# A change to a kernel

A Trainium2 kernel in raw Bass. Each change is traced through the code before it is run; then its result is given, and at the end why.

## The inputs

From the reference program:

~~~python
kernel_name = 'mk_adj_resnorm_d2_adj_r2_974245'
_drawn_inputs = setup_inputs
def setup_inputs(seed: int=0):
    np.random.seed(seed)
    _w = jnp.asarray
    def _rec_inputs():
        import jax
        import jax.numpy as jnp
        _gk = jax.random.key(seed)
        x = -0.0005207 + 1.001 * jax.random.normal(jax.random.fold_in(_gk, 1), (8192, 128), jnp.float32)
        _a = jax.random.bernoulli(jax.random.fold_in(_gk, 2), 0.000244141, (8192, 8192))
        _a = jnp.logical_or(_a, jnp.eye(8192, dtype=bool))
        _af = _a.astype(jnp.float32)
        _af = _af * jax.random.uniform(jax.random.fold_in(_gk, 3), (8192, 8192), jnp.float32, 0.05, 1)
        adj = _af
        return (x, adj)
    x, adj = _rec_inputs()
    def _L0_gnn_setup():
        import jax, jax.numpy as jnp
        import numpy as np
        ALPHA = 0.1
        N, F = (8192, 128)
        key = jax.random.key(seed)
        k1, k2, k3 = jax.random.split(key, 3)
        x = jax.random.normal(k1, (N, F), dtype=jnp.float32)
        adj = jax.random.uniform(k2, (N, N), dtype=jnp.float32)
        h = jax.random.normal(k3, (N, F), dtype=jnp.float32)
        return {'x': x, 'adj': adj, 'h': h}
    _L0_gnn_all = _L0_gnn_setup()
    _L0_gnn_in = {k: v for k, v in _L0_gnn_all.items() if k in ('h',)}
    del _L0_gnn_all
    def _L1_gnn_setup():
        import jax, jax.numpy as jnp
        import numpy as np
        N = 6144
        F_IN = 128
        F_OUT = 128
        key = jax.random.key(seed)
        k1, k2, k3, k4, k5, k6, k7 = jax.random.split(key, 7)
        stdv = 1.0 / np.sqrt(F_OUT)
        return {'feats': jax.random.normal(k1, (N, F_IN), dtype=jnp.float32), 'node_adj': jax.random.normal(k2, (N, N), dtype=jnp.float32), 'edge_adj': jax.random.normal(k3, (N, N), dtype=jnp.float32), 'node_weight': jax.random.uniform(k4, (2 * F_IN, F_OUT), dtype=jnp.float32, minval=-stdv, maxval=stdv), 'node_bias': jax.random.uniform(k5, (F_OUT,), dtype=jnp.float32, minval=-stdv, maxval=stdv), 'edge_weight': jax.random.uniform(k6, (F_IN, F_OUT), dtype=jnp.float32, minval=-stdv, maxval=stdv), 'edge_bias': jax.random.uniform(k7, (F_OUT,), dtype=jnp.float32, minval=-stdv, maxval=stdv)}
    _L1_gnn_all = _L1_gnn_setup()
    _L1_gnn_in = {k: v for k, v in _L1_gnn_all.items() if k in ('node_weight', 'node_bias', 'edge_weight', 'edge_bias')}
    del _L1_gnn_all
    return {'x': x, 'adj': adj, 'L0_gnn_h': _L0_gnn_in['h'], 'L1_gnn_node_weight': _L1_gnn_in['node_weight'], 'L1_gnn_node_bias': _L1_gnn_in['node_bias'], 'L1_gnn_edge_weight': _L1_gnn_in['edge_weight'], 'L1_gnn_edge_bias': _L1_gnn_in['edge_bias']}
def setup_inputs(seed=0):
    import zlib
    import numpy as np
    out = dict(_drawn_inputs(seed))
    spreads = {}
    factors = {}
    for name, (base, spread) in spreads.items():
        noise = np.random.default_rng([zlib.crc32(name.encode()), seed]).standard_normal(out[name].shape)
        drawn = base * np.exp(spread * noise) if base else spread * noise
        out[name] = jnp.asarray(drawn.astype(out[name].dtype))
    for name, factor in factors.items():
        out[name] = (out[name] * factor).astype(out[name].dtype)
    return out
~~~

## The kernel

This version passes the check below. Parts that the changes do not touch are left out, as marked.

~~~python
import concourse.bass as bass
from concourse import mybir
from contextlib import ExitStack
def two_layer_graph_kernel(nc, x, adj, h, wn, bn, we, be, out, x1_rows):
    fp32, bf16, fp16 = mybir.dt.float32, mybir.dt.bfloat16, mybir.dt.float16
    i32, u32 = mybir.dt.int32, mybir.dt.uint32
    ALU = mybir.AluOpType
    ACT = mybir.ActivationFunctionType
    AX = mybir.AxisListType
    P = 128
    N, F = x.shape
    ALPHA, EPS = 0.1, 1e-5
    TILES = N // P
    RING = 4
    LAST = TILES // RING
    SEG = 64
    SEGS = N // SEG
    K1 = 16
    K2 = 8
    BLOCKS = 3
    ITEMS = BLOCKS * P
    PARTS = 4
    PW = N // PARTS
    LIFT = 2.0 ** 20
    LARGE = 3.0e38
    SEG_ROW, SEG_NO = range(2)
    FIELDS = 6
    COLUMN, ROW, VALUE = range(3)
    CW = 512
    CB = CW // P
    SLOTS = 4
    TURNS = N // CW // SLOTS
    x_blocks = x.rearrange("(b p) f -> p b f", p=P)
    h_blocks = h.rearrange("(b p) f -> p b f", p=P)
    x1_blocks = x1_rows.rearrange("(b p) f -> p b f", p=P)
    out_blocks = out.rearrange("(b p) f -> p b f", p=P)
    adj_tiles = adj.rearrange("(t p) c -> p t c", p=P)
    adj_segments = adj.rearrange("r (g c) -> (r g) c", c=SEG)
    adj_chunks = adj.rearrange("(t p) (u s c) -> p t u s c", p=P, s=SLOTS, c=CW)
    ctx = ExitStack()
    with ctx:
        def sb(name, shape, dt=fp32):
            return ctx.enter_context(nc.sbuf_tensor(name, shape, dt))
        def pair(name, shape, dt=fp32):
            return [sb(f"{name}{i}", shape, dt) for i in range(2)]
        def ring(name, shape, dt=fp32):
            return [sb(f"{name}{s}", shape, dt) for s in range(RING)]
        def sem(name):
            return ctx.enter_context(nc.semaphore(name))
        ident = sb("ident", [P, P])
        ones = sb("ones", [P, P])
        before = sb("before", [P, P])
        place_no = sb("place_no", [P, K1 + ITEMS], fp16)
        row_no = sb("row_no", [P, P])
        seg_no = sb("seg_no", [P, SEGS])
# ... lines 56 to 59 left out
        A = pair("adj", [P, N])
# ... lines 61 to 85 left out
        held3 = pair("held3_", [P, BLOCKS, K2])
        left = pair("left", [P, BLOCKS, K2])
        entry2 = pair("entry2_", [P, BLOCKS, K2, FIELDS], bf16)
        place2 = pair("place2_", [P, BLOCKS, K2 + ITEMS], bf16)
        rec2 = pair("rec2_", [P, BLOCKS, FIELDS])
        edge = pair("edge", [P, BLOCKS, 3])
        edge_col = ring("edge_col", [P, BLOCKS], u32)
        edges = sb("edges", [P, TILES, BLOCKS, 3])
        columns = sb("columns", [P, TILES, BLOCKS], u32)
        diag_val = sb("diag_val", [P, TILES, 1])
        diag_pos = sb("diag_pos", [P, TILES, 1])
        deg = sb("deg", [P, TILES, 1])
        cnt = sb("cnt", [P, TILES, BLOCKS])
        largest = sb("largest", [P, TILES, 1])
        ends1 = sb("ends1", [P, TILES, 1])
        ends2 = sb("ends2", [P, TILES, BLOCKS])
        least = sb("least", [P, TILES, 1])
        G = ring("gathered", [P, BLOCKS, F])
        pick = pair("pick", [P, BLOCKS + 1, 2, P])
        X1 = sb("X1", [P, TILES, F])
        xt = ring("xt", [P, F])
        ht = ring("ht", [P, F])
        r = pair("r", [P, F])
        node = pair("node", [P, F])
        stats = pair("stats", [P, 6])
        mv = pair("mv", [P, 2])
        std = pair("std", [P, 1])
        rstd = pair("rstd", [P, 1])
        sumsT2 = [A[i][:, 0:2 * P].rearrange("p (a i) -> p a i", a=2) for i in range(2)]
        x1_tile = [A[i][:, 4 * P:5 * P] for i in range(2)]
        bad = sb("bad", [P, 8])
        bad_any = sb("bad_any", [P, 1])
        verdict = sb("verdict", [1, 1], i32)
        bank = [ctx.enter_context(nc.psum_tensor(f"bank{i}", [P, 512], fp32)) for i in range(8)]
# ... lines 120 to 125 left out
        proj2 = bank[4:6]
        judged = bank[0]
        wait_carrier = sem("wait_carrier")
        const_ready = sem("const_ready")
        weights_landed = sem("weights_landed")
# ... lines 131 to 135 left out
        x1_landed = sem("x1_landed")
        out_landed = sem("out_landed")
        (diag_apart, diag_ready, converted, folded, top_ready, counts1_ready, entry1_ready, place1_ready,
         packed1_ready, rec1_ready, seg_index_ready, edges_found, counts2_ready, entry2_ready, place2_ready,
         packed2_ready, rec2_ready, edge_ready, pick_ready, acc_ready, var_ready, std_ready, x1_ready) = [
            sem(n) for n in
            ("diag_apart", "diag_ready", "converted", "folded", "top_ready", "counts1_ready", "entry1_ready",
             "place1_ready", "packed1_ready", "rec1_ready", "seg_index_ready", "edges_found", "counts2_ready",
             "entry2_ready", "place2_ready", "packed2_ready", "rec2_ready", "edge_ready", "pick_ready",
             "acc_ready", "var_ready", "std_ready", "x1_ready")]
        (diag_step, fold_step, base_step_done, index_step, entry2_step, edge_step,
         scan_step, found_step, norm_step, scale_step) = [
            sem(n) for n in
            ("diag_step", "fold_step", "base_step_done", "index_step", "entry2_step", "edge_step",
             "scan_step", "found_step", "norm_step", "scale_step")]
        (edge_col2_ready, x1_tile_ready, pick2_ready, sums2_ready, sumsT2_ready, proj2_ready, node_ready, var2_ready,
         std2_ready, result_ready, norm2_step, scale2_step) = [
            sem(n) for n in
            ("edge_col2_ready", "x1_tile_ready", "pick2_ready", "sums2_ready", "sumsT2_ready", "proj2_ready", "node_ready",
             "var2_ready", "std2_ready", "result_ready", "norm2_step", "scale2_step")]
        columns_ready = sem("columns_ready")
        verdict_step = sem("verdict_step")
        bad_ready = sem("bad_ready")
        judged_ready = sem("judged_ready")
        verdict_ready = sem("verdict_ready")
        def need(eng, s, value):
            if not isinstance(value, int) or value > 0:
                eng.wait_ge(s, value)
        def hold(eng, s, value):
            if not isinstance(value, int) or value > 0:
                eng.wait_ge(s, value)
                eng.sem_inc(wait_carrier, 1)
        def of(turn, j, lag):
            t = turn * RING + (j - lag)
            if isinstance(t, int) and not 0 <= t < TILES:
                return None
            return t, (j - lag) % RING, turn + (j - lag) // RING
        def steps(eng, step, lag):
            for j in range(2 * RING):
                step(j // RING, j % RING)
            with eng.Fori(2, LAST) as turn:
                for j in range(RING):
                    step(turn, j)
            for j in range(lag):
                step(LAST + j // RING, j % RING)
# ... lines 181 to 194 left out
                 "node_ready", "var_ready", "std_ready", "tile_done", "step"]
        S = {l: {n: sem(f"general_{n}_{l}") for n in names} for l in (1, 2)}
# ... lines 197 to 199 left out
        def _(sp):
            def loads(turn, j):
                if now := of(turn, j, 0):
                    t, s, _ = now
                    i = s % 2
                    for q in range(PARTS):
                        hold(sp, converted, t * PARTS + (q + 1 - 2 * PARTS))
                        sp.dma_start(A[i][:, q * PW:(q + 1) * PW], adj_tiles[:, t, q * PW:(q + 1) * PW])\
                            .then_inc(adj_landed[i][q], 16)
                if now := of(turn, j, 3):
                    t, s, _ = now
                    hold(sp, var_ready, t - (RING - 1))
                    sp.dma_start(xt[s][:, :], x_blocks[:, t, :]).then_inc(rows_landed[s], 16)
                    sp.dma_start(ht[s][:, :], h_blocks[:, t, :]).then_inc(rows_landed[s], 16)
            steps(sp, loads, 3)
            sp.dma_start(Wn, wn.rearrange("(a p) f -> p a f", p=P)).then_inc(weights_landed, 16)
            sp.dma_start(We, we).then_inc(weights_landed, 16)
            sp.dma_start(bn_row, bn.rearrange("(a f) -> a f", a=1)).then_inc(weights_landed, 16)
            sp.dma_start(be_row, be.rearrange("(a f) -> a f", a=1)).then_inc(weights_landed, 16)
            half = TILES - 8
            sp.wait_ge(x1_ready, half)
            sp.dma_start(x1_blocks[:, 0:half, :], X1[:, 0:half, :]).then_inc(x1_landed, 16)
            sp.wait_ge(x1_ready, TILES)
            sp.dma_start(x1_blocks[:, half:TILES, :], X1[:, half:TILES, :]).then_inc(x1_landed, 16)
            with sp.Fori(0, TILES) as t:
                hold(sp, result_ready, t + 1)
                sp.dma_start(out_blocks[:, t, :], X1[:, t, :]).then_inc(out_landed, 16)
            sp.wait_ge(out_landed, 16 * TILES)
            sp.wait_ge(verdict_ready, 1)
            general = sp.value_load(verdict[0:1, 0:1], min_val=0, max_val=1)
            with sp.If(general > 0):
                sp.dma_start(gX, x_blocks).then_inc(g_blocks_landed, 16)
                sp.dma_start(gH, h_blocks).then_inc(g_blocks_landed, 16)
                for l in (1, 2):
                    if l == 2:
                        sp.wait_ge(S[1]["chunk_transposed"], CHUNK0 + TILES * TURNS * SLOTS)
# ... lines 236 to 246 left out
        def _(pool):
# ... lines 248 to 251 left out
            pool.memset(eps[:, :], EPS).then_inc(const_ready, 1)
            pool.memset(base[:, 0:1], float(-SEGS - 1)).then_inc(const_ready, 1)
            pool.memset(base[:, 1:2], float(SEG - 1)).then_inc(const_ready, 1)
            pool.memset(base_step[:, 0:1], float(P * SEGS)).then_inc(const_ready, 1)
            pool.memset(base_step[:, 1:2], float(P)).then_inc(const_ready, 1)
            for to, first, across in ((place_no, -K1, 0), (row_no, 1, 0), (seg_no, 1, 0)):
                pool.iota(to[:, :], [[1, to.shape[1]]], base=first, channel_multiplier=across,
# ... lines 259 to 267 left out
            def apart(t, s, own):
                i = s % 2
                for q in range(PARTS):
                    hold(pool, adj_landed[i][q], own * 32 + (s // 2 * 16 + 16))
                hold(pool, diag_ready, t - 1)
                own_block = A[i][:, :].rearrange("p (b c) -> p b c", c=P)[:, t, :]
                gp.tensor_tensor(diag[i][:, :], own_block, ident[:, :], ALU.mult).then_inc(diag_step, 1)
                hold(pool, diag_step, t + 1)
                gp.tensor_tensor(own_block, own_block, diag[i][:, :], ALU.subtract).then_inc(diag_apart, 1)
            def segment_entries(t, i):
                hold(pool, top_ready, t + 1)
                hold(pool, packed1_ready, t - 1)
                gp.tensor_tensor(entry1[i][:, :, SEG_ROW], my_row[:, :], held[i][:, :], ALU.mult)
                gp.tensor_copy(entry1[i][:, :, SEG_NO], top[i][:, :]).then_inc(entry1_ready, 1)
            def segment_gather(t, i, s):
# ... lines 283 to 292 left out
                gp.tensor_tensor(own_col[i][:, :], own_col[i][:, :], rec1[i][:, :, SEG_ROW], ALU.add)
                gp.tensor_tensor(base[:, :], base[:, :], base_step[:, :], ALU.add).then_inc(base_step_done, 1)
                hold(pool, index_step, 3 * t + 2)
                gp.tensor_scalar(seg_index[i][:, :], seg_at[i][:, :], 0.0, None, ALU.max).then_inc(index_step, 1)
                hold(pool, index_step, 3 * t + 3)
                for b in range(BLOCKS):
# ... lines 299 to 302 left out
            def edge_gather(t, i, s):
                hold(pool, rec2_ready, t + 1)
                q, e = rec2[i], edge[i]
                gp.tensor_scalar(e[:, :, COLUMN], q[:, :, 1], float(SEG), float(-SEG), ALU.mult, ALU.add)
                gp.tensor_tensor(e[:, :, VALUE], q[:, :, 3], q[:, :, 4], ALU.add).then_inc(edge_step, 1)
                gp.tensor_copy(e[:, :, ROW], q[:, :, 0])
                hold(pool, edge_step, 2 * t + 1)
                gp.tensor_tensor(e[:, :, COLUMN], e[:, :, COLUMN], q[:, :, 2], ALU.add)
                gp.tensor_tensor(e[:, :, VALUE], e[:, :, VALUE], q[:, :, 5], ALU.add).then_inc(edge_step, 1)
                hold(pool, acc_ready, t - (RING - 1))
                hold(pool, edge_step, 2 * t + 2)
                gp.tensor_copy(edges[:, t, :, :], e[:, :, :])
                gp.tensor_scalar(edge_col[s][:, :], e[:, :, COLUMN], 0.0, None, ALU.max).then_inc(edge_ready, 1)
                hold(pool, edge_ready, t + 1)
                for b in range(BLOCKS):
# ... lines 318 to 321 left out
            def layer1(turn, j):
                if now := of(turn, j, -1):
                    apart(*now)
                if now := of(turn, j, 1):
                    segment_gather(now[0], now[1] % 2, now[1])
                if now := of(turn, j, 3):
                    edge_gather(now[0], now[1] % 2, now[1])
                if now := of(turn, j, 0):
                    segment_entries(now[0], now[1] % 2)
# ... lines 331 to 338 left out
            pool.wait_ge(edge_ready, TILES)
            gp.tensor_scalar(columns[:, :, :], edges[:, :, :, COLUMN], 0.0, None, ALU.max).then_inc(columns_ready, 1)
            pool.wait_ge(columns_ready, 1)
            def next_columns(t, s):
                hold(pool, sums2_ready, t - (RING - 1))
                gp.tensor_copy(edge_col[s][:, :], columns[:, t, :]).then_inc(edge_col2_ready, 1)
            def layer2(turn, j):
                if now := of(turn, j, -1):
                    next_columns(*now[:2])
                t, s, _ = of(turn, j, 0)
                hold(pool, sums2_ready, t - (RING - 1))
                hold(pool, edge_col2_ready, t + 1)
                for b in range(BLOCKS):
                    gp.indirect_dma_start(
                        out=G[s][:, b, :], out_offset=None, in_=x1_rows,
                        in_offset=bass.IndirectOffsetOnAxis(ap=edge_col[s][:, b:b + 1], axis=0),
                        bounds_check=N - 1, oob_is_err=False).then_inc(gathered2[s], 16)
            pool.wait_ge(acc_ready, TILES)
            next_columns(0, 0)
            pool.wait_ge(x1_landed, 32)
            for j in range(2 * RING):
                layer2(j // RING, j % RING)
            with pool.Fori(2, LAST - 1) as turn:
                for j in range(RING):
                    layer2(turn, j)
            for j in range(RING):
                layer2(LAST - 1, j)
        @block.tensor
        def _(pe):
            pe.wait_ge(const_ready, 14)
            def segments_before(t, s):
                i = s % 2
                need(pe, top_ready, t + 1)
                nc.tensor.matmul(counts[i][:, 0:1], before[:, :], deg[:, t, :], start=True, stop=True)\
                    .then_inc(counts1_ready, 1)
            def edges_before(t, s):
                i = s % 2
                need(pe, edges_found, t + 1)
                nc.tensor.matmul(edge_counts[i], before[:, :], cnt[:, t, :], start=True, stop=False)
                for b in range(1, BLOCKS):
                    last = nc.tensor.matmul(edge_counts[i][:, b:BLOCKS], ones[:, :], cnt[:, t, 0:BLOCKS - b],
                                            start=False, stop=(b == BLOCKS - 1))
                last.then_inc(counts2_ready, 1)
            def segment_list(t, s):
                i = s % 2
                need(pe, place1_ready, t + 1)
                need(pe, entry1_ready, t + 1)
                need(pe, rec1_ready, t - 1)
                for b in range(BLOCKS):
                    for k in range(K1):
                        at = K1 - k + b * P
                        last = nc.tensor.matmul(packed1[i][:, 2 * b:2 * b + 2], place1[i][:, at:at + P],
                                                entry1[i][:, k, :], start=(k == 0), stop=(k == K1 - 1))
                last.then_inc(packed1_ready, 1)
# ... lines 393 to 406 left out
            def row_sums(t, s, own):
                i = s % 2
                need(pe, gathered[s], own * (16 * BLOCKS) + 16 * BLOCKS)
                need(pe, pick_ready, t + 1)
                need(pe, rows_landed[s], own * 32 + 32)
                need(pe, var_ready, t - 1)
                for b in range(BLOCKS):
                    nc.tensor.matmul(acc1[i][:, 0:F], pick[i][:, b, 1, :], G[s][:, b, :],
                                     start=(b == 0), stop=False)
                nc.tensor.matmul(acc1[i][:, 0:F], pick[i][:, BLOCKS, 1, :], xt[s][:, :], start=False, stop=True)\
                    .then_inc(acc_ready, 1)
            def layer1(turn, j):
                if now := of(turn, j, 4):
                    row_sums(*now)
                if now := of(turn, j, 0):
                    segments_before(*now[:2])
                if now := of(turn, j, 2):
                    edges_before(*now[:2])
                if now := of(turn, j, 0):
                    segment_list(*now[:2])
                if now := of(turn, j, 2):
                    edge_list(*now[:2])
            steps(pe, layer1, 4)
            pe.wait_ge(weights_landed, 64)
            def layer2(turn, j):
                if now := of(turn, j, 0):
                    t, s, own = now
                    i = s % 2
                    need(pe, gathered2[s], own * (16 * BLOCKS) + 16 * BLOCKS)
                    need(pe, x1_tile_ready, t + 1)
                    need(pe, pick2_ready, t + 1)
                    need(pe, sumsT2_ready, t - 1)
                    for b in range(BLOCKS):
                        nc.tensor.matmul(sums2[i][:, 0:2 * P], G[s][:, b, :], pick[i][:, b, :, :],
                                         start=(b == 0), stop=False)
                    nc.tensor.matmul(sums2[i][:, 0:2 * P], x1_tile[i], pick[i][:, BLOCKS, :, :],
                                     start=False, stop=True).then_inc(sums2_ready, 1)
                if now := of(turn, j, 1):
                    t, s, _ = now
                    i = s % 2
                    need(pe, sumsT2_ready, t + 1)
                    need(pe, var2_ready, t - 1)
                    node, edge_out = proj2[i][:, 0:F], proj2[i][:, F:2 * F]
                    nc.tensor.matmul(node, sumsT2[i][:, 0, :], Wn[:, 0, :], start=True, stop=False)
                    nc.tensor.matmul(node, ones[0:1, :], bn_row, start=False, stop=True)
                    nc.tensor.matmul(edge_out, sumsT2[i][:, 1, :], We, start=True, stop=False)
                    nc.tensor.matmul(edge_out, ident[:, :], X1[:, t, :], start=False, stop=False)
                    nc.tensor.matmul(edge_out, ones[0:1, :], be_row, start=False, stop=True)\
                        .then_inc(proj2_ready, 1)
            steps(pe, layer2, 1)
            pe.wait_ge(bad_ready, 1)
            nc.tensor.matmul(judged[:, 0:1], ones[:, :], bad_any[:, :], start=True, stop=True).then_inc(judged_ready, 1)
            pe.wait_ge(verdict_ready, 1)
            general = pe.value_load(verdict[0:1, 0:1], min_val=0, max_val=1)
            with pe.If(general > 0):
                pe.wait_ge(g_blocks_landed, 32)
                pe.wait_ge(zero_ready, 1)
                for l in (1, 2):
# ... lines 465 to 468 left out
                    def transposes(n, s, u_turn):
                        pe.wait_ge(chunk_landed[l][s], 16 * u_turn + 16)
                        pe.wait_ge(q["adjT_ready"], n + (ADJT0 - 1))
                        for b in range(CB):
                            last = nc.tensor.transpose(tp[s % 2][:, b * P:(b + 1) * P],
                                                       chunk[s][:, b * P:(b + 1) * P], ident[:, :])
                        last.then_inc(q["chunk_transposed"], 1)
                    def products(n, s, u):
                        pe.wait_ge(q["adjT_ready"], n + (ADJT0 + 1))
                        if l == 2:
                            pe.wait_ge(q["masks_ready"], n + 1)
                        parts = [adjT] if l == 1 else [adjT, posT, negT]
                        for b in range(CB):
                            for a, part in enumerate(parts):
                                last = nc.tensor.matmul(acc[a][:, 0:F], part[s % 2][:, b * P:(b + 1) * P],
                                                        rows[:, u * (SLOTS * CB) + (s * CB + b), :],
                                                        start=False, stop=False, skip_group_check=True)
                        last.then_inc(q["adjT_used"], 1)
                    with pe.Fori(0, TILES) as t:
# ... lines 488 to 499 left out
                        for a in range(1 if l == 1 else 3):
                            last = nc.tensor.matmul(acc[a][:, 0:F], zero, ident[:, :], start=False, stop=True,
                                             skip_group_check=True)
                        last.then_inc(q["acc_ready"], 1)
                        if l == 2:
                            pe.wait_ge(q["sums_ready"], t + 1)
# ... lines 506 to 516 left out
        def _(act):
            act.wait_ge(const_ready, 14)
            def first_magnitudes(t, s, own):
                i = s % 2
                need(act, diag_apart, t + 1)
                need(act, diag_ready, t)
                nc.scalar.activation(discard[:, :], diag[i][:, :], ACT.Copy,
                                     accum_out=diag_val[:, t, :]).then_inc(diag_ready, 1)
                need(act, folded, t - 1)
                magnitudes(t, i, 0)
            def magnitudes(t, i, q):
                nc.scalar.activation(mag[i][:, q * PW:(q + 1) * PW], A[i][:, q * PW:(q + 1) * PW], ACT.Abs,
                                     scale=LIFT).then_inc(converted, 1)
            def segment_records(t, s):
                i = s % 2
                need(act, packed1_ready, t + 1)
                need(act, entry2_ready, t - 1)
                nc.scalar.activation(rec1[i][:, :, :], packed1[i][:, 0:2 * BLOCKS].rearrange("p (b c) -> p b c", c=2),
                                     ACT.Copy).then_inc(rec1_ready, 1)
            def edge_records(t, s):
                i = s % 2
                need(act, packed2_ready, t + 1)
                need(act, edge_ready, t - 1)
                nc.scalar.activation(rec2[i][:, :, :],
                                     packed2[i][:, 0:FIELDS * BLOCKS].rearrange("p (b c) -> p b c", c=FIELDS),
                                     ACT.Copy).then_inc(rec2_ready, 1)
            def deviation(t, s):
                i = s % 2
                need(act, var_ready, t + 1)
                nc.scalar.activation(std[i][:, :], mv[i][:, 1:2], ACT.Sqrt, bias=eps[:, :]).then_inc(std_ready, 1)
            def layer1(turn, j):
                if now := of(turn, j, 1):
                    segment_records(*now[:2])
                if now := of(turn, j, -1):
                    first_magnitudes(*now)
                if now := of(turn, j, 3):
                    edge_records(*now[:2])
                if now := of(turn, j, -1):
                    for q in range(1, PARTS):
                        magnitudes(now[0], now[1] % 2, q)
                if now := of(turn, j, 4):
                    deviation(*now[:2])
# ... lines 559 to 568 left out
            def layer2(turn, j):
                if now := of(turn, j, 0):
                    t, s, _ = now
                    i = s % 2
                    need(act, sums2_ready, t - 1)
                    nc.scalar.activation(x1_tile[i], X1[:, t, :], ACT.Copy).then_inc(x1_tile_ready, 1)
                if now := of(turn, j, 1):
                    t, s, _ = now
                    i = s % 2
                    need(act, sums2_ready, t + 1)
                    nc.scalar.activation(sumsT2[i], sums2[i][:, 0:2 * P].rearrange("p (a i) -> p a i", a=2),
                                         ACT.Copy).then_inc(sumsT2_ready, 1)
                if now := of(turn, j, 2):
                    t, s, _ = now
                    i = s % 2
                    need(act, proj2_ready, t + 1)
                    need(act, var2_ready, t - 1)
                    nc.scalar.activation(node[i][:, :], proj2[i][:, 0:F], ACT.Relu).then_inc(node_ready, 1)
                if now := of(turn, j, 3):
                    t, s, _ = now
                    i = s % 2
                    need(act, var2_ready, t + 1)
                    nc.scalar.activation(std[i][:, :], mv[i][:, 1:2], ACT.Sqrt, bias=eps[:, :]).then_inc(std2_ready, 1)
            act.wait_ge(x1_ready, TILES)
            steps(act, layer2, 3)
            act.wait_ge(verdict_ready, 1)
# ... lines 595 to 614 left out
        def _(dve):
            ve = nc.vector
            dve.wait_ge(const_ready, 14)
            FOLDS = 4
            def fold(t, s):
# ... lines 620 to 623 left out
                for n in range(FOLDS):
                    if n:
                        need(dve, fold_step, FOLDS * t + n)
                    ve.tensor_tensor(by_segment[:, :, 0:width], by_segment[:, :, 0:width],
                                     by_segment[:, :, width:2 * width], ALU.max).then_inc(fold_step, 1)
                    width //= 2
                need(dve, fold_step, FOLDS * t + FOLDS)
                ve.tensor_reduce(seg_max[i][:, :], by_segment[:, :, 0:4], AX.X, ALU.max).then_inc(folded, 1)
            def filled_segments(t, s):
                i = s % 2
                need(dve, folded, t + 1)
                ve.scalar_tensor_tensor(filled[:, :], seg_max[i][:, :], 0.0, seg_no[:, :], ALU.is_gt, ALU.mult)\
                    .then_inc(scan_step, 1)
            def last_8(t, s):
                i = s % 2
                hold(dve, entry1_ready, t - 1)
                hold(dve, scan_step, 4 * t + 1)
                ve.max(top[i][:, 0:8], filled[:, :]).then_inc(scan_step, 1)
            def without_8(t, s):
                i = s % 2
                hold(dve, scan_step, 4 * t + 2)
                ve.match_replace(rest[:, :], top[i][:, 0:8], filled[:, :], 0.0).then_inc(scan_step, 1)
            def next_8(t, s):
                i = s % 2
                hold(dve, scan_step, 4 * t + 3)
                ve.max(top[i][:, 8:16], rest[:, :]).then_inc(scan_step, 1)
            def how_many(t, s):
                i = s % 2
                need(dve, scan_step, 4 * t + 4)
                ve.tensor_scalar(held[i][:, :], top[i][:, :], 0.0, 0.0, ALU.is_gt, ALU.add,
                                 accum_out=deg[:, t, :]).then_inc(top_ready, 1)
            def largest_8(t, s, own):
                i = s % 2
                hold(dve, segs_gathered[s], own * (16 * BLOCKS) + 16 * BLOCKS)
                for b in range(BLOCKS):
                    last = ve.max(val[i][:, b, :], segs[i][:, b, :])
                last.then_inc(found_step, 1)
                ve.tensor_reduce(least[:, t, :], segs[i][:, :, :], AX.XY, ALU.min)
            def where(t, s):
                i = s % 2
                hold(dve, found_step, 4 * t + 1)
                for b in range(BLOCKS):
                    last = ve.max_index(col[i][:, b, :], val[i][:, b, :], segs[i][:, b, :])
                last.then_inc(found_step, 1)
                ve.scalar_tensor_tensor(held2[i][:, :, :], val[i][:, :, :], 0.0,
                                        in_use[i][:, :].unsqueeze(2).to_broadcast([P, BLOCKS, K2]),
                                        ALU.is_gt, ALU.mult).then_inc(found_step, 1)
            def other_than_diagonal(t, s):
                i = s % 2
                need(dve, found_step, 4 * t + 2)
                ve.tensor_tensor(not_own[i][:, :, :], col[i][:, :, :],
                                 own_col[i][:, :].unsqueeze(2).to_broadcast([P, BLOCKS, K2]),
                                 ALU.not_equal).then_inc(found_step, 1)
                ve.tensor_reduce(largest[:, t, :], val[i][:, :, :], AX.XY, ALU.max)
                need(dve, found_step, 4 * t + 3)
                ve.tensor_reduce(cnt[:, t, :], held2[i][:, :, :], AX.X, ALU.add)
            def entries_held(t, s):
                i = s % 2
                need(dve, found_step, 4 * t + 4)
                ve.tensor_tensor(held3[i][:, :, :], held2[i][:, :, :], not_own[i][:, :, :], ALU.mult)\
                    .then_inc(edges_found, 1)
            def segment_places(t, s):
                i = s % 2
                need(dve, counts1_ready, t + 1)
                ve.tensor_tensor(ends1[:, t, :], counts[i][:, 0:1], deg[:, t, :], ALU.add)
                need(dve, packed1_ready, t - 1)
                ve.tensor_scalar(place1[i][:, :], place_no[:, :], counts[i][:, 0:1], None, ALU.is_equal)\
                    .then_inc(place1_ready, 1)
            def edge_entries(t, s):
                i = s % 2
                e = entry2[i]
                need(dve, edges_found, t + 1)
                ve.tensor_tensor(left[i][:, :, :], val[i][:, :, :], held3[i][:, :, :], ALU.mult).then_inc(entry2_step, 1)
                need(dve, packed2_ready, t - 1)
                for field in (SEG_ROW, SEG_NO):
                    ve.tensor_tensor(e[:, :, :, field], rec1[i][:, :, field:field + 1].to_broadcast([P, BLOCKS, K2]),
                                     held3[i][:, :, :], ALU.mult)
                ve.tensor_tensor(e[:, :, :, 2], col[i][:, :, :], held3[i][:, :, :], ALU.mult)
            def value_part(t, s, part):
                i = s % 2
                need(dve, entry2_step, 5 * t + (2 * part - 5))
                ve.tensor_copy(entry2[i][:, :, :, part], left[i][:, :, :]).then_inc(entry2_step if part < 5 else entry2_ready, 1)
            def value_left(t, s, part):
                i = s % 2
                need(dve, entry2_step, 5 * t + (2 * part - 4))
                ve.tensor_tensor(left[i][:, :, :], left[i][:, :, :], entry2[i][:, :, :, part], ALU.subtract)\
                    .then_inc(entry2_step, 1)
            def edge_places(t, s):
                i = s % 2
                need(dve, counts2_ready, t + 1)
                ve.tensor_tensor(ends2[:, t, :], edge_counts[i], cnt[:, t, :], ALU.add)
                need(dve, packed2_ready, t - 1)
                for b in range(BLOCKS):
                    last = ve.tensor_scalar(place2[i][:, b, :], place_no[:, K1 - K2:K1 + ITEMS],
                                            edge_counts[i][:, b:b + 1], None, ALU.is_equal)
                last.then_inc(place2_ready, 1)
            def value_picks(t, s):
                i = s % 2
                need(dve, edge_ready, t + 1)
                need(dve, acc_ready, t - 1)
                for b in range(BLOCKS):
                    ve.tensor_scalar(pick[i][:, b, 1, :], row_no[:, :], edges[:, t, b, ROW:ROW + 1],
                                     edges[:, t, b, VALUE:VALUE + 1], ALU.is_equal, ALU.mult)
                ve.tensor_scalar(pick[i][:, BLOCKS, 1, :], ident[:, :], diag_val[:, t, :], None, ALU.mult)\
                    .then_inc(pick_ready, 1)
            def moments(t, s):
                i = s % 2
                need(dve, acc_ready, t + 1)
                ve.scalar_tensor_tensor(r[i][:, :], acc1[i][:, 0:F], 1.0 - ALPHA, xt[s][:, :],
                                        ALU.mult, ALU.add).then_inc(norm_step, 1)
                need(dve, norm_step, 3 * t + 1)
                ve.scalar_tensor_tensor(r[i][:, :], ht[s][:, :], ALPHA, r[i][:, :],
                                        ALU.mult, ALU.add).then_inc(norm_step, 1)
                need(dve, norm_step, 3 * t + 2)
                ve.bn_stats(stats[i][:, :], r[i][:, :]).then_inc(norm_step, 1)
                hold(dve, norm_step, 3 * t + 3)
                ve.bn_aggr(mv[i][:, :], stats[i][:, :]).then_inc(var_ready, 1)
            def scaled(t, s):
                i = s % 2
                need(dve, std_ready, t + 1)
                ve.reciprocal(rstd[i][:, :], std[i][:, :]).then_inc(scale_step, 1)
                need(dve, scale_step, t + 1)
                ve.tensor_scalar(X1[:, t, :], r[i][:, :], mv[i][:, 0:1], rstd[i][:, :],
                                 ALU.subtract, ALU.mult).then_inc(x1_ready, 1)
            def layer1(turn, j):
                new = of(turn, j, 0)
# ... lines 750 to 778 left out
                    value_left(*old[:2], 3)
                if new:
                    segment_places(*new[:2])
                if old:
                    value_part(*old[:2], 4)
                if now := of(turn, j, 3):
                    value_picks(*now[:2])
                if old:
                    value_left(*old[:2], 4)
                    edge_places(*old[:2])
                    value_part(*old[:2], 5)
            steps(dve, layer1, 5)
            dve.wait_ge(edges_found, TILES)
            dve.wait_ge(diag_ready, TILES)
            everywhere = ALU.max
            ve.tensor_scalar(diag_pos[:, :, 0], diag_val[:, :, 0], 0.0, None, ALU.is_gt)
            ve.tensor_reduce(bad[:, 0:1], deg[:, :, 0], AX.X, everywhere)
            ve.tensor_reduce(bad[:, 1:2], largest[:, :, 0], AX.X, everywhere)
            ve.tensor_reduce(bad[:, 2:3], cnt[:, :, :], AX.XY, everywhere)
            ve.tensor_reduce(bad[:, 3:4], ends1[:, :, 0], AX.X, everywhere)
            ve.tensor_reduce(bad[:, 4:5], ends2[:, :, :], AX.XY, everywhere)
            ve.tensor_reduce(bad[:, 5:6], least[:, :, 0], AX.X, ALU.min)
            ve.tensor_reduce(bad[:, 6:7], diag_val[:, :, 0], AX.X, ALU.min).then_inc(verdict_step, 1)
            dve.wait_ge(verdict_step, 1)
            ve.tensor_scalar(bad[:, 0:1], bad[:, 0:1], float(K1), None, ALU.is_ge)
            ve.tensor_scalar(bad[:, 1:2], bad[:, 1:2], LARGE, None, ALU.is_gt)
            ve.tensor_scalar(bad[:, 2:3], bad[:, 2:3], float(K2), None, ALU.is_ge)
            ve.tensor_scalar(bad[:, 3:5], bad[:, 3:5], float(ITEMS), None, ALU.is_gt)
            ve.tensor_scalar(bad[:, 5:7], bad[:, 5:7], 0.0, None, ALU.is_lt).then_inc(verdict_step, 1)
            dve.wait_ge(verdict_step, 2)
            ve.tensor_reduce(bad_any[:, :], bad[:, 0:7], AX.X, ALU.add).then_inc(bad_ready, 1)
            dve.wait_ge(acc_ready, TILES)
            def both_picks(t, s):
                i = s % 2
                need(dve, sums2_ready, t - 1)
                for b in range(BLOCKS):
                    ve.tensor_scalar(pick[i][:, b, 0, :], row_no[:, :], edges[:, t, b, ROW:ROW + 1], None, ALU.is_equal)
                    ve.tensor_scalar(pick[i][:, b, 1, :], row_no[:, :], edges[:, t, b, ROW:ROW + 1],
                                     edges[:, t, b, VALUE:VALUE + 1], ALU.is_equal, ALU.mult)
                ve.tensor_scalar(pick[i][:, BLOCKS, 0, :], ident[:, :], diag_pos[:, t, :], None, ALU.mult)
                ve.tensor_scalar(pick[i][:, BLOCKS, 1, :], ident[:, :], diag_val[:, t, :], None, ALU.mult)\
                    .then_inc(pick2_ready, 1)
            def moments2(t, s):
                i = s % 2
                need(dve, node_ready, t + 1)
                ve.tensor_tensor(r[i][:, :], node[i][:, :], proj2[i][:, F:2 * F], ALU.add).then_inc(norm2_step, 1)
                need(dve, norm2_step, 2 * t + 1)
                ve.bn_stats(stats[i][:, :], r[i][:, :]).then_inc(norm2_step, 1)
                hold(dve, norm2_step, 2 * t + 2)
                ve.bn_aggr(mv[i][:, :], stats[i][:, :]).then_inc(var2_ready, 1)
            def scaled2(t, s):
                i = s % 2
                need(dve, std2_ready, t + 1)
                ve.reciprocal(rstd[i][:, :], std[i][:, :]).then_inc(scale2_step, 1)
                need(dve, scale2_step, t + 1)
                ve.tensor_scalar(X1[:, t, :], r[i][:, :], mv[i][:, 0:1], rstd[i][:, :],
                                 ALU.subtract, ALU.mult).then_inc(result_ready, 1)
            def layer2(turn, j):
                if now := of(turn, j, 0):
                    both_picks(*now[:2])
                if now := of(turn, j, 4):
                    scaled2(*now[:2])
                if now := of(turn, j, 3):
                    moments2(*now[:2])
            dve.wait_ge(x1_landed, 32)
            steps(dve, layer2, 4)
            dve.wait_ge(judged_ready, 1)
            ve.tensor_scalar(verdict[:, :], judged[0:1, 0:1], 0.0, None, ALU.is_gt).then_inc(verdict_ready, 1)
            dve.wait_ge(verdict_ready, 1)
            general = dve.value_load(verdict[0:1, 0:1], min_val=0, max_val=1)
            with dve.If(general > 0):
                dve.wait_ge(g_blocks_landed, 32)
                nc.vector.memset(zero, 0.0).then_inc(zero_ready, 1)
                for l in (1, 2):
                    q = S[l]
                    dve.sem_inc(q["acc_free"], FREE0)
                    STEPS = 4
                    with dve.Fori(0, TILES) as t:
                        done = [0]
                        def step(ins):
                            done[0] += 1
                            ins.then_inc(q["step"], 1)
                            dve.wait_ge(q["step"], t * STEPS + done[0])
                        if l == 2:
                            with dve.Fori(0, TURNS) as u:
                                for s in range(SLOTS):
# ... lines 865 to 868 left out
                                    nc.vector.tensor_scalar(negT[s % 2], adjT[s % 2], 0.0, None, ALU.is_lt)\
                                        .then_inc(q["masks_ready"], 1)
                        dve.wait_ge(q["acc_ready"], t + 1)
                        if l == 1:
                            step(nc.vector.scalar_tensor_tensor(g_r[:, :], acc[0][:, 0:F], 1.0 - ALPHA, gX[:, t, :],
# ... lines 874 to 896 left out
_INS = ["x", "adj", "L0_gnn_h", "L1_gnn_node_weight", "L1_gnn_node_bias", "L1_gnn_edge_weight", "L1_gnn_edge_bias"]
def kernel(**inputs):
# ... lines 899 to 904 left out
    for name in _INS:
        a = _np.ascontiguousarray(inputs[name])
        arrays[f"in_{name}"] = a
        args.append(nc.dram_tensor(f"in_{name}", a.shape, _mybir.dt.from_np(a.dtype), kind="ExternalInput").ap())
    shape = inputs["x"].shape
    args.append(nc.dram_tensor("out_0", shape, _mybir.dt.float32, kind="ExternalOutput").ap())
    args.append(nc.dram_tensor("x1_rows", shape, _mybir.dt.float32, kind="Internal").ap())
# ... lines 912 to 915 left out
~~~

## The check

Each version is built for the chip and then run in the instruction-level simulator with its race detector on. The run must end, and the outputs must be finite and agree with the reference within bounds. A version can fail by a data race, a semaphore race, a deadlock, NaN or inf, wrong values, a read of memory that it has not written, or a refusal by the build. The simulator fills memory that was never written with NaN and refuses most reads of bytes that still belong to an earlier tile.

## Change 1, to the kernel above

~~~diff
--- before.py
+++ after.py
@@ -32,7 +32,7 @@
     TURNS = N // CW // SLOTS
     x_blocks = x.rearrange("(b p) f -> p b f", p=P)
     h_blocks = h.rearrange("(b p) f -> p b f", p=P)
-    x1_blocks = x1_rows.rearrange("(b p) f -> p b f", p=P)
+    x1_turns = x1_rows.rearrange("(u s p) f -> p u s f", s=RING, p=P)
     out_blocks = out.rearrange("(b p) f -> p b f", p=P)
     adj_tiles = adj.rearrange("(t p) c -> p t c", p=P)
     adj_segments = adj.rearrange("r (g c) -> (r g) c", c=SEG)
@@ -103,6 +103,7 @@
         G = ring("gathered", [P, BLOCKS, F])
         pick = pair("pick", [P, BLOCKS + 1, 2, P])
         X1 = sb("X1", [P, TILES, F])
+        X1_turns = X1[:, :, :].rearrange("p (u s) f -> p u s f", s=RING)
         xt = ring("xt", [P, F])
         ht = ring("ht", [P, F])
         r = pair("r", [P, F])
@@ -211,16 +212,17 @@
                     hold(sp, var_ready, t - (RING - 1))
                     sp.dma_start(xt[s][:, :], x_blocks[:, t, :]).then_inc(rows_landed[s], 16)
                     sp.dma_start(ht[s][:, :], h_blocks[:, t, :]).then_inc(rows_landed[s], 16)
+                if j == RING - 1 and (not isinstance(turn, int) or turn >= 2):
+                    hold(sp, x1_ready, (turn - 1) * RING)
+                    sp.dma_start(x1_turns[:, turn - 2, :, :], X1_turns[:, turn - 2, :, :]).then_inc(x1_landed, 16)
             steps(sp, loads, 3)
             sp.dma_start(Wn, wn.rearrange("(a p) f -> p a f", p=P)).then_inc(weights_landed, 16)
             sp.dma_start(We, we).then_inc(weights_landed, 16)
             sp.dma_start(bn_row, bn.rearrange("(a f) -> a f", a=1)).then_inc(weights_landed, 16)
             sp.dma_start(be_row, be.rearrange("(a f) -> a f", a=1)).then_inc(weights_landed, 16)
-            half = TILES - 8
-            sp.wait_ge(x1_ready, half)
-            sp.dma_start(x1_blocks[:, 0:half, :], X1[:, 0:half, :]).then_inc(x1_landed, 16)
-            sp.wait_ge(x1_ready, TILES)
-            sp.dma_start(x1_blocks[:, half:TILES, :], X1[:, half:TILES, :]).then_inc(x1_landed, 16)
+            for turn in (LAST - 2, LAST - 1):
+                sp.wait_ge(x1_ready, (turn + 1) * RING)
+                sp.dma_start(x1_turns[:, turn, :, :], X1_turns[:, turn, :, :]).then_inc(x1_landed, 16)
             with sp.Fori(0, TILES) as t:
                 hold(sp, result_ready, t + 1)
                 sp.dma_start(out_blocks[:, t, :], X1[:, t, :]).then_inc(out_landed, 16)
@@ -355,7 +357,7 @@
                         bounds_check=N - 1, oob_is_err=False).then_inc(gathered2[s], 16)
             pool.wait_ge(acc_ready, TILES)
             next_columns(0, 0)
-            pool.wait_ge(x1_landed, 32)
+            pool.wait_ge(x1_landed, 16 * LAST)
             for j in range(2 * RING):
                 layer2(j // RING, j % RING)
             with pool.Fori(2, LAST - 1) as turn:
@@ -788,6 +790,39 @@
                     edge_places(*old[:2])
                     value_part(*old[:2], 5)
             steps(dve, layer1, 5)
+            def both_picks(t, s):
+                i = s % 2
+                need(dve, sums2_ready, t - 1)
+                for b in range(BLOCKS):
+                    ve.tensor_scalar(pick[i][:, b, 0, :], row_no[:, :], edges[:, t, b, ROW:ROW + 1], None, ALU.is_equal)
+                    ve.tensor_scalar(pick[i][:, b, 1, :], row_no[:, :], edges[:, t, b, ROW:ROW + 1],
+                                     edges[:, t, b, VALUE:VALUE + 1], ALU.is_equal, ALU.mult)
+                ve.tensor_scalar(pick[i][:, BLOCKS, 0, :], ident[:, :], diag_pos[:, t, :], None, ALU.mult)
+                ve.tensor_scalar(pick[i][:, BLOCKS, 1, :], ident[:, :], diag_val[:, t, :], None, ALU.mult)\
+                    .then_inc(pick2_ready, 1)
+            def moments2(t, s):
+                i = s % 2
+                need(dve, node_ready, t + 1)
+                ve.tensor_tensor(r[i][:, :], node[i][:, :], proj2[i][:, F:2 * F], ALU.add).then_inc(norm2_step, 1)
+                need(dve, norm2_step, 2 * t + 1)
+                ve.bn_stats(stats[i][:, :], r[i][:, :]).then_inc(norm2_step, 1)
+                hold(dve, norm2_step, 2 * t + 2)
+                ve.bn_aggr(mv[i][:, :], stats[i][:, :]).then_inc(var2_ready, 1)
+            def scaled2(t, s):
+                i = s % 2
+                need(dve, std2_ready, t + 1)
+                ve.reciprocal(rstd[i][:, :], std[i][:, :]).then_inc(scale2_step, 1)
+                need(dve, scale2_step, t + 1)
+                ve.tensor_scalar(X1[:, t, :], r[i][:, :], mv[i][:, 0:1], rstd[i][:, :],
+                                 ALU.subtract, ALU.mult).then_inc(result_ready, 1)
+            def layer2(turn, j):
+                if now := of(turn, j, 0):
+                    both_picks(*now[:2])
+                if now := of(turn, j, 4):
+                    scaled2(*now[:2])
+                if now := of(turn, j, 3):
+                    moments2(*now[:2])
+            steps(dve, layer2, 4)
             dve.wait_ge(edges_found, TILES)
             dve.wait_ge(diag_ready, TILES)
             everywhere = ALU.max
@@ -807,41 +842,6 @@
             ve.tensor_scalar(bad[:, 5:7], bad[:, 5:7], 0.0, None, ALU.is_lt).then_inc(verdict_step, 1)
             dve.wait_ge(verdict_step, 2)
             ve.tensor_reduce(bad_any[:, :], bad[:, 0:7], AX.X, ALU.add).then_inc(bad_ready, 1)
-            dve.wait_ge(acc_ready, TILES)
-            def both_picks(t, s):
-                i = s % 2
-                need(dve, sums2_ready, t - 1)
-                for b in range(BLOCKS):
-                    ve.tensor_scalar(pick[i][:, b, 0, :], row_no[:, :], edges[:, t, b, ROW:ROW + 1], None, ALU.is_equal)
-                    ve.tensor_scalar(pick[i][:, b, 1, :], row_no[:, :], edges[:, t, b, ROW:ROW + 1],
-                                     edges[:, t, b, VALUE:VALUE + 1], ALU.is_equal, ALU.mult)
-                ve.tensor_scalar(pick[i][:, BLOCKS, 0, :], ident[:, :], diag_pos[:, t, :], None, ALU.mult)
-                ve.tensor_scalar(pick[i][:, BLOCKS, 1, :], ident[:, :], diag_val[:, t, :], None, ALU.mult)\
-                    .then_inc(pick2_ready, 1)
-            def moments2(t, s):
-                i = s % 2
-                need(dve, node_ready, t + 1)
-                ve.tensor_tensor(r[i][:, :], node[i][:, :], proj2[i][:, F:2 * F], ALU.add).then_inc(norm2_step, 1)
-                need(dve, norm2_step, 2 * t + 1)
-                ve.bn_stats(stats[i][:, :], r[i][:, :]).then_inc(norm2_step, 1)
-                hold(dve, norm2_step, 2 * t + 2)
-                ve.bn_aggr(mv[i][:, :], stats[i][:, :]).then_inc(var2_ready, 1)
-            def scaled2(t, s):
-                i = s % 2
-                need(dve, std2_ready, t + 1)
-                ve.reciprocal(rstd[i][:, :], std[i][:, :]).then_inc(scale2_step, 1)
-                need(dve, scale2_step, t + 1)
-                ve.tensor_scalar(X1[:, t, :], r[i][:, :], mv[i][:, 0:1], rstd[i][:, :],
-                                 ALU.subtract, ALU.mult).then_inc(result_ready, 1)
-            def layer2(turn, j):
-                if now := of(turn, j, 0):
-                    both_picks(*now[:2])
-                if now := of(turn, j, 4):
-                    scaled2(*now[:2])
-                if now := of(turn, j, 3):
-                    moments2(*now[:2])
-            dve.wait_ge(x1_landed, 32)
-            steps(dve, layer2, 4)
             dve.wait_ge(judged_ready, 1)
             ve.tensor_scalar(verdict[:, :], judged[0:1, 0:1], 0.0, None, ALU.is_gt).then_inc(verdict_ready, 1)
             dve.wait_ge(verdict_ready, 1)
~~~

### Trace

1. The diff, hunk by hunk.
   - `x1_blocks` becomes `x1_turns`, a DRAM view `p u s f` of `x1_rows`.
   - `X1_turns` is a view of `X1` with tiles split into turn and slot.
   - SP `loads` gains a store of four X1 tiles per turn, gated by `x1_ready` and incrementing `x1_landed`.
   - The two large stores become a Python loop over turns `LAST - 2` and `LAST - 1`.
   - Pool waits for `16 * LAST` on `x1_landed` instead of 32.
   - On the Vector queue `both_picks`, `moments2`, `scaled2`, `layer2` and `steps(dve, layer2, 4)` move in front of the verdict work.
   - The waits `dve.wait_ge(acc_ready, TILES)` and `dve.wait_ge(x1_landed, 32)` disappear.

2. Views. N = 8192, TILES = 64, RING = 4, LAST = 16. Row `(u*4 + s)*128 + p` equals tile `4u + s`, partition p. `X1_turns[:, u, s, :]` is tile `4u + s` as well. Both sides are `[128, 4, 128]`, with dim 0 the partitions on the SBUF side. The remaining dims step inside a partition row, as the Trainium skill's page on SBUF requires. The shapes and addresses agree. A use of `x1_blocks` inside the left-out lines cannot be excluded, and none is printed after the change.

3. Which turns are stored? `steps` calls Python turns 0 and 1, for which `turn >= 2` is false. The `Fori(2, 16)` stores u = 0 through 13 at `j == 3`. The lag tail runs j = 0, 1, 2 at turn 16, so it never reaches `j == 3`. The later loop stores 14 and 15. That is 16 stores of 16 increments, 256 in all. The pool wait of `16 * LAST` = 256 needs every store, so no partial sum of several DMAs on one semaphore can satisfy it early.

4. Are the gates right? At turn 2 the wait is `x1_ready >= 4`, and tiles 0 to 3 are stored. At turn 9 it is 32, and tiles 28 to 31 are stored. At turn 15 it is 56, covering 52 to 55. The last two wait for 60 and 64. `scaled` increments `x1_ready` once per tile on the writing instruction itself, so the bytes are complete.

5. Can the new wait on SP stall the loads for ever? At turn 2, j = 3, SP has issued adjacency tiles up to 11 and x and h tiles up to 8. The wait needs tile 3 scaled. `steps(dve, layer1, 5)` has a largest lag of five, so the Vector work for tile 3 falls by step 8, which folds at most tile 8. Pool runs `apart` one tile ahead, hence tile 9, already issued. Row loads up to 8 include tile 3. At turn 15 tile 55 is needed by step 60, against adjacency tiles up to 63. The placement of `scaled` is in the left-out part of `layer1`, but it cannot exceed lag five. No cycle appears.

6. Removed `acc_ready` wait: can `both_picks(0)` overwrite `pick[0]` while `row_sums` of tile 62 reads it? `moments` waits for `acc_ready >= t + 1` and `scaled` needs its results. The X1 tiles must all be produced inside `steps(dve, layer1, 5)`, as nothing later increments `x1_ready`. Therefore `moments(63)` has already waited for 64 on the same queue. This suspicion closes.

7. Removed `x1_landed` wait: could `scaled2` overwrite X1 while a store still reads it? `scaled2(0)` waits for `std2_ready >= 1`. The deviation follows `var2_ready`, from `moments2`, which follows `node_ready`, then `proj2_ready`, `sumsT2_ready` and `sums2_ready`. The matmuls for `sums2` wait for `gathered2[s]`, and Pool issues those gathers after `pool.wait_ge(x1_landed, 16 * LAST)`. All 16 stores have landed by then. `moments2` writes `r` behind the same chain. Closed by that Pool wait.

8. Does moving layer 2 ahead of `bad_ready` deadlock? PE runs `steps(pe, layer2, 1)` before `pe.wait_ge(bad_ready, 1)`, so layer 2 never needs the verdict. ACT waits for `verdict_ready` only after its layer 2 steps. SP waits for `result_ready`, which now comes earlier. No cycle.

9. Who writes the inputs of the moved `both_picks`? `row_no` and `ident` are constants. `edges` for all tiles was written before the layer 1 picks that wait for `edge_ready`. `diag_val` comes from ACT with `.then_inc(diag_ready, 1)`, and the layer 1 chain has already used it. What remains is `diag_pos`, read by `ve.tensor_scalar(pick[i][:, BLOCKS, 0, :], ident[:, :], diag_pos[:, t, :], None, ALU.mult)`.

10. Where is `diag_pos` written? The printed writer is `ve.tensor_scalar(diag_pos[:, :, 0], diag_val[:, :, 0], 0.0, None, ALU.is_gt)`, just after `everywhere = ALU.max`. In the old order that stood before `both_picks`. Now `steps(dve, layer2, 4)` precedes it on the same Vector queue. At trip t = 0 the fourth operand column `diag_pos[:, 0, :]` has no writer yet. The same holds at t = 31 and t = 63, because the writer comes after the entire layer. Could a semaphore help? The writer is later in the same in-order queue, so no wait could place it earlier. The buffer is a separate `sb("diag_pos", [P, TILES, 1])`, not a view of something filled earlier.

11. Consequence. The first `both_picks(0)` reads 128 never-written fp32 scalars, which the simulator fills with NaN. Even off the diagonal, 0 times NaN is NaN, so `pick[0][:, 3, 0, :]` would be all NaN. The `sums2` matmul would then carry it to the node half, `node`, `r` and `out`. The `is_gt` result computed afterwards comes too late for every tile.

12. Other moved reads. The verdict work reads `deg`, `largest`, `cnt`, `ends1`, `ends2`, `least` and `diag_val`, none of which layer 2 writes. `judged` in `bank[0]` is written after PE's layer 2, as before. The added Vector instructions keep their own `norm2_step` and `scale2_step` waits.

13. Weighing. The stores, counts and removed waits hold. The fault is that `diag_pos` is read by layer 2 before its only printed write, on every schedule and in the first moved tile. The forecast is a read of never-written memory, met at the read itself; if the simulator lets the read pass, the NaN spreads to the output instead.

Verdict before the run: it reads memory that it has not written, or goes out of bounds (chance of passing: 3 in 100).

### Result

The version read memory that it had not written, or went out of bounds.

~~~text
RuntimeError: Attempt to read data for sbuf tensor diag_pos (id: 77) accessed memory that's uninitialized
~~~

## Trying a fix

Step 10 found this fault: the message names sbuf tensor diag_pos (id 77), which `both_picks` reads ahead of its only printed writer. A repair must put that write and a completion wait or an explicit drain before layer 2, and the patch moves its `diag_ready` wait along with the write; the rest of the verdict work can stay behind.

~~~diff
--- before.py
+++ after.py
@@ -823,9 +823,10 @@
                 if now := of(turn, j, 3):
                     moments2(*now[:2])
+            dve.wait_ge(diag_ready, TILES)
+            ve.tensor_scalar(diag_pos[:, :, 0], diag_val[:, :, 0], 0.0, None, ALU.is_gt).then_inc(verdict_step, 1)
+            dve.wait_ge(verdict_step, 1)
             steps(dve, layer2, 4)
             dve.wait_ge(edges_found, TILES)
-            dve.wait_ge(diag_ready, TILES)
             everywhere = ALU.max
-            ve.tensor_scalar(diag_pos[:, :, 0], diag_val[:, :, 0], 0.0, None, ALU.is_gt)
             ve.tensor_reduce(bad[:, 0:1], deg[:, :, 0], AX.X, everywhere)
             ve.tensor_reduce(bad[:, 1:2], largest[:, :, 0], AX.X, everywhere)
@@ -835,5 +836,5 @@
             ve.tensor_reduce(bad[:, 5:6], least[:, :, 0], AX.X, ALU.min)
             ve.tensor_reduce(bad[:, 6:7], diag_val[:, :, 0], AX.X, ALU.min).then_inc(verdict_step, 1)
-            dve.wait_ge(verdict_step, 1)
+            dve.wait_ge(verdict_step, 2)
             ve.tensor_scalar(bad[:, 0:1], bad[:, 0:1], float(K1), None, ALU.is_ge)
             ve.tensor_scalar(bad[:, 1:2], bad[:, 1:2], LARGE, None, ALU.is_gt)
@@ -841,5 +842,5 @@
             ve.tensor_scalar(bad[:, 3:5], bad[:, 3:5], float(ITEMS), None, ALU.is_gt)
             ve.tensor_scalar(bad[:, 5:7], bad[:, 5:7], 0.0, None, ALU.is_lt).then_inc(verdict_step, 1)
-            dve.wait_ge(verdict_step, 2)
+            dve.wait_ge(verdict_step, 3)
             ve.tensor_reduce(bad_any[:, :], bad[:, 0:7], AX.X, ALU.add).then_inc(bad_ready, 1)
             dve.wait_ge(judged_ready, 1)
~~~

All 64 columns of `diag_pos` are written and complete before `both_picks(0)`. The extra increment shifts the later `verdict_step` waits to 2 and 3, each still ordered before the next increment. `diag_ready` reaches 64 in layer 1 without help from layer 2, so no cycle arises. The remaining risk is a fault in layer 2 that the early stop hid, such as the removed `x1_landed` wait; the chain of step 7 argues against it. Chance of passing: 87 in 100.

The patched version passed the check.

The run confirms that the patched order passes in the simulator; the patched version was not run on a chip. The patch cures the fault and gives up only that the `diag_pos` write and its two waits now precede layer 2. No run tested the wait on `verdict_step` alone. The forecast that `diag_ready` reaches 64 rests partly on left-out lines, where ACT's layer 1 is likely run. The write need only be complete before its reader, so "must" with "before layer 2" was too strict: writing each column inside `both_picks`, with a wait after the write, is another place (not run).

## Why change 1 failed

A value must be written before its first read; here writer and reader stand on one in-order queue, so the code's order decides. Before the change the writer preceded layer 2, with the `verdict_step` and `acc_ready` waits between. The Trainium skill's VectorE page adds that program order alone does not make a same-engine read-after-write safe. A chip's result would not be reliable either: layer 2 would multiply by leftover SBUF contents (not run).

The trace in hindsight. Step 10 decided it. One slip there: "the fourth operand column `diag_pos[:, 0, :]`" is false, since `diag_pos` is the third argument of that call, after `pick` and `ident`. The NaN route in step 11 is not run, because the read itself was refused.

The patched version keeps the 16 stores and the 256 count, still leaves out both removed waits, and passes; that supports steps 2 to 8 in the simulator. It also settles step 2's doubt about `x1_blocks` in left-out lines. Step 5 rested partly on the left-out body of `layer1`, bounded by lag five.

To carry over. When a block moves earlier on one engine's queue, list every buffer it reads and check that each writer is still ordered before it, especially a small write that stands beside later, unrelated work; for a writer on the same engine, check also that a completion wait that covers it, or an explicit drain, still stands between it and its reader.
